# A change to a kernel

A Trainium2 kernel in raw Bass. Each change is traced through the code before it is run; then its result is given, and at the end why.

## The inputs

From the reference program:

~~~python
kernel_name = 'mk_seq_postln_d4_jaxref_r4_6b13e6'
~~~

The reference program's inputs, by name, type and shape:

~~~text
L0_attn_x: float32 [2, 1024, 1024]
L0_attn_Wqk_w: float32 [256, 1024]
L0_attn_Wqk_b: float32 [256]
L0_attn_Wv_w: float32 [128, 1024]
L0_attn_Wv_b: float32 [128]
L0_attn_Wo_w: float32 [1024, 128]
L0_attn_Wo_b: float32 [1024]
L0_ffn_up: float32 [16, 64, 256]
L0_ffn_down: float32 [16, 256, 64]
L0_ffn_perm: int32 [1024]
L1_attn_conv_w: float32 [3, 1024, 768]
L1_attn_conv_b: float32 [768]
L1_attn_wq: float32 [256, 16, 64]
L1_attn_bq: float32 [16, 64]
L1_attn_wk: float32 [256, 16, 64]
L1_attn_bk: float32 [16, 64]
L1_attn_wv: float32 [256, 16, 64]
L1_attn_bv: float32 [16, 64]
L1_attn_wo: float32 [16, 64, 256]
L1_attn_bo: float32 [256]
L1_attn_proj_w: float32 [256, 1024]
L1_attn_proj_b: float32 [1024]
L1_ffn_weight: float32 [1024, 1024]
L1_ffn_bias: float32 [1024]
L1_ffn_gate_w: float32 [8, 1024]
L1_ffn_in_channel_scale: float32 [8, 1024]
L1_ffn_out_channel_scale: float32 [8, 1024]
L2_attn_in_proj_w: float32 [1024, 4096]
L2_attn_conv_w: float32 [2048, 4]
L2_attn_conv_b: float32 [2048]
L2_attn_x_proj_w: float32 [96, 2048]
L2_attn_dt_proj_w: float32 [2048, 64]
L2_attn_dt_bias: float32 [2048]
L2_attn_A_log: float32 [2048, 16]
L2_attn_D_param: float32 [2048]
L2_attn_out_proj_w: float32 [1024, 2048]
L2_attn_dt_ln_w: float32 [64]
L2_attn_B_ln_w: float32 [16]
L2_attn_C_ln_w: float32 [16]
L2_ffn_w_packed: int32 [1024, 512]
L2_ffn_w_scales: float32 [1024, 8]
L2_ffn_perm: int32 [1024]
L2_ffn_bias: float32 [1024]
L3_attn_Wqkv: float32 [1024, 768]
L3_attn_bqkv: float32 [768]
L3_attn_Wo: float32 [256, 1024]
L3_attn_bo: float32 [1024]
L3_ffn_base_W: float32 [1024, 1024]
L3_ffn_base_b: float32 [1024]
L3_ffn_router_W: float32 [15, 1024]
L3_ffn_router_b: float32 [15]
L3_ffn_A: float32 [8, 16, 1024]
L3_ffn_B: float32 [8, 1024, 16]
L3_ffn_expert_map: int32 [15]
~~~

## The kernel

This version passes the check below. Parts that the changes do not touch are left out, as marked.

~~~python
import numpy as np
import concourse.bass as bass
from concourse import mybir
from contextlib import ExitStack
F32 = mybir.dt.float32
F32R = mybir.dt.float32r
I32 = mybir.dt.int32
U32 = mybir.dt.uint32
ACT = mybir.ActivationFunctionType
ALU = mybir.AluOpType
AX = mybir.AxisListType
P = 128
D = 1024
KT = D // P
BATCH, SEQ = 2, 1024
T = BATCH * SEQ
NT = 512
CHUNKS = T // NT
PAD = 1
def cols(X, c, shift=0):
    per = SEQ // NT
    at = PAD + (c % per) * NT + shift
    return X[:, :, c // per, at:at + NT]
class Stage:
    used = []
    def __init__(self, nc, name):
        self.nc, self.name, self.ctx, self.sems = nc, name, ExitStack(), []
# ... lines 28 to 33 left out
    def sb(self, name, shape, dt=F32):
        return self.ctx.enter_context(self.nc.sbuf_tensor(f"{self.name}_{name}", shape, dt))
    def ps(self, name, shape):
        return self.ctx.enter_context(self.nc.psum_tensor(f"{self.name}_{name}", shape, F32))
    def sem(self, name):
        self.sems.append(self.nc.alloc_semaphore(f"{self.name}_{name}"))
        return self.sems[-1]
# ... lines 41 to 44 left out
class Chain:
    def __init__(self, eng, sem):
        self.eng, self.sem, self.n = eng, sem, 0
    def link(self, ins):
        self.n += 1
        ins.then_inc(self.sem, 1)
        self.eng.wait_ge(self.sem, self.n)
class LayerNorm:
    PARTS, LAST_PARTS = 2, 4
    def __init__(self, s, K, nz=2):
        self.s, self.K, self.nz = s, K, nz
        self.z = s.sb("z", [P, nz, KT, NT]) if nz else None
        self.sq = s.sb("sq", [P, KT, NT])
        self.part = s.sb("part", [P, 4, NT])
        self.stats = s.ps("stats", [P, 2, NT])
        self.halved = s.sem("ln_halved")
        self.summed = s.sem("ln_summed")
        self.mean = s.sem("ln_mean")
        self.centred = s.sem("ln_centred")
# ... lines 64 to 70 stand in the diff
    def parts(self, i):
        n = self.LAST_PARTS if i == CHUNKS - 1 else self.PARTS
        w = KT // n
        return [slice(q * w, (q + 1) * w) for q in range(n)]
    def v_centre(self, v, i):
        v.wait_ge(self.mean, i + 1)
        for ks in self.parts(i):
            z = self.chunk(i)[:, ks]
# ... lines 79 to 86 stand in the diff
        z, a, b = self.chunk(i), self.part[:, 0:2], self.part[:, 2:4]
        if z_ok is not None:
            g.wait_ge(z_ok, i * KT + 4)
        if i:
            g.wait_ge(self.mean, i)
        g.tensor_tensor(a, z[:, 0:2], z[:, 2:4], ALU.add).then_inc(self.halved, 1)
        if z_ok is not None:
            g.wait_ge(z_ok, i * KT + 8)
        g.tensor_tensor(b, z[:, 4:6], z[:, 6:8], ALU.add).then_inc(self.halved, 1)
        g.wait_ge(self.halved, 4 * i + 2)
        g.tensor_tensor(a, a, b, ALU.add).then_inc(self.summed, 1)
    def g_sqsums(self, g, i):
        sq = self.sq
        g.wait_ge(self.squared, self.PARTS * i + 1)
        g.tensor_tensor(sq[:, 0:2], sq[:, 0:2], sq[:, 2:4], ALU.add).then_inc(self.halved, 1)
        g.wait_ge(self.squared, self.PARTS * i + 2)
        g.tensor_tensor(sq[:, 4:6], sq[:, 4:6], sq[:, 6:8], ALU.add).then_inc(self.halved, 1)
        g.wait_ge(self.halved, 4 * i + 4)
        g.tensor_tensor(sq[:, 0:2], sq[:, 0:2], sq[:, 4:6], ALU.add).then_inc(self.sqsummed, 1)
    def t_mean(self, t, i):
# ... lines 107 to 110 left out
        t.matmul(self.stats[:, 0, :], self.K.mean_w[:, :], self.part[:, 1], start=False, stop=True).then_inc(self.mean, 1)
    def t_var(self, t, i):
# ... lines 113 to 116 left out
        t.matmul(self.stats[:, 1, :], self.K.mean_w[:, :], self.sq[:, 1], start=False, stop=True).then_inc(self.var, 1)
    def t_mean_tile(self, t, m, z_ok, before):
# ... lines 119 to 122 left out
        last = t.matmul(self.stats[:, 0, :], self.K.mean_w[:, :], self.chunk(i)[:, m], start=m == 0, stop=m == KT - 1)
        if m == KT - 1:
            last.then_inc(self.mean, 1)
    def t_var_last(self, t):
        i = CHUNKS - 1
        t.wait_ge(self.done, i)
        for q, ks in enumerate(self.parts(i)):
            t.wait_ge(self.squared, self.PARTS * i + q + 1)
            for k in range(ks.start, ks.stop):
                last = t.matmul(self.stats[:, 1, :], self.K.mean_w[:, :], self.sq[:, k], start=k == 0, stop=k == KT - 1)
        last.then_inc(self.var, 1)
    def a_square(self, a, i):
        if i:
            a.wait_ge(self.var, i)
        for q, ks in enumerate(self.parts(i)):
            a.wait_ge(self.centred, self.PARTS * i + q + 1)
# ... lines 139 to 145 stand in the diff
        self.X = sb("state", [P, KT, BATCH, PAD + SEQ + PAD])
        self.mean_w = sb("mean_w", [P, P])
        self.eps = sb("eps", [P, 1])
        self.eps6 = sb("eps6", [P, 1])
        self.ident = sb("ident", [P, P])
        self.one = sb("one", [P, 1])
        self.out_stored = ctx.enter_context(nc.semaphore("out_stored"))
        with nc.semaphore("const_set") as set_, nc.Block() as block:
            @block.vector
            def _(v):
                v.memset(self.mean_w[:, :], 1.0 / D)
                v.memset(self.eps[:, :], 1e-5)
                v.memset(self.eps6[:, :], 1e-6)
                v.memset(self.one[:, :], 1.0)
                for b in range(BATCH):
                    v.memset(self.X[:, :, b, 0:PAD], 0.0)
                    v.memset(self.X[:, :, b, PAD + SEQ:], 0.0)
            @block.gpsimd
            def _(g):
                g.memset(self.ident[:, :], 0.0).then_inc(set_, 1)
# ... lines 166 to 168 left out
ACC = 4
class DenseLN:
    NZ = 2
    MEAN_AT, VAR_AT = 0, 3
    CENTRE_AT, SCALE_AT = 0, 4
    TILE_SUMS_AT = {5: (0, 1, 2), 6: (3, 4), 7: (5, 6)}
    def __init__(self, s, K, acc=ACC):
        self.s, self.K, self.ln, self.ACC = s, K, LayerNorm(s, K, self.NZ), acc
        self.acc = s.ps("acc", [P, acc, NT])
        self.acc_ready = s.sem("acc_ready")
        self.acc_free = s.sem("acc_free")
        self.v_order = s.sem("v_order")
    def t_before(self, t, i): pass
    def v_before(self, v, i): pass
    def a_before(self, a, i): pass
    def t_after(self, t, i, m): pass
    def v_after(self, v, i, m): pass
    def a_after(self, a, i): pass
    def t_start(self, t): pass
    def v_start(self, v): pass
    def a_start(self, a): pass
# ... lines 190 to 199 left out
    def tensor(self, t):
        self.t_start(t)
        for i in range(CHUNKS):
            self.t_before(t, i)
            for m in range(KT):
                n = i * KT + m
                if n >= self.ACC:
                    t.wait_ge(self.acc_free, n - self.ACC + 1)
                self.t_tile(t, i, m, self.acc[:, n % self.ACC, :]).then_inc(self.acc_ready, 1)
# ... lines 209 to 215 left out
        self.ln.t_mean_tile(t, KT - 1, self.acc_free, (CHUNKS - 1) * KT)
        self.ln.t_var_last(t)
    def v_stats(self, v, n):
        i = self.due(n, self.CENTRE_AT)
        if i is not None:
            self.ln.v_centre(v, i)
        i = self.due(n, self.SCALE_AT)
        if i is not None:
            self.ln.v_scale(v, i, self.link, cols(self.K.X, i))
    def vector(self, v):
        self.link = Chain(v, self.v_order).link
        self.v_start(v)
        for i in range(CHUNKS):
            self.v_before(v, i)
# ... lines 230 to 238 stand in the diff
        for n in range(CHUNKS * KT, (CHUNKS + 1) * KT):
            self.v_stats(v, n)
        self.ln.v_centre(v, CHUNKS - 1)
        self.ln.v_scale(v, CHUNKS - 1, self.link, cols(self.K.X, CHUNKS - 1))
    def gpsimd(self, g): pass
    def run(self, nc):
        with nc.Block() as block:
            @block.sync
            def _(e):
                self.sync(e)
            @block.gpsimd
            def _(g):
                self.gpsimd(g)
                for i in range(CHUNKS - 1):
                    self.ln.g_sums(g, i, self.acc_free if self.NZ else None)
                    self.ln.g_sqsums(g, i)
            @block.tensor
            def _(t):
                self.tensor(t)
            @block.vector
            def _(v):
# ... lines 260 to 263 left out
    def scalar(self, a):
        self.a_start(a)
        for i in range(CHUNKS):
            self.a_before(a, i)
            if i:
                self.ln.a_square(a, i - 1)
                self.ln.a_std(a, i - 1)
            self.a_after(a, i)
        self.ln.a_square(a, CHUNKS - 1)
        self.ln.a_std(a, CHUNKS - 1)
class ThinLN(DenseLN):
    NZ = 3
    MEAN_AT, VAR_AT = 3, 8
    CENTRE_AT, SCALE_AT = 3, 9
HEADS, HE = 8, 16
HD = HEADS * HE
# ... lines 280 to 284 left out
class L0Attn:
    def __init__(self, nc, K, w):
        self.nc, self.K, self.w = nc, K, w
    def project(self, s, o):
        nc, K, w = self.nc, self.K, self.w
        W = s.sb("W", [P, KT, 3 * HD])
# ... lines 291 to 293 left out
        acc = s.ps("acc", [P, 4, NT])
        vacc = s.ps("vacc", [P, 2, NT])
        idx_in, b_in = s.sem("idx_in"), s.sem("b_in")
        idx2_ok = s.sem("idx2_ok")
        w_in = [s.sem(f"w_in{k}") for k in range(KT)]
        x_in = [[s.sem(f"x_in{k}_{b_}") for b_ in range(BATCH)] for k in range(KT)]
        acc_ready, hi_ok, lo_ok = s.sem("acc_ready"), s.sem("hi_ok"), s.sem("lo_ok")
# ... lines 301 to 366 left out
    def attend(self, s, o):
        nc, K, w = self.nc, self.K, self.w
# ... lines 369 to 374 left out
        Kk = s.sb("K", [P, G, SEQ], F32R)
# ... lines 376 to 382 left out
        S = s.ps("S", [P, 2, SEQ])
# ... lines 384 to 395 left out
        with nc.Block() as block:
# ... lines 397 to 477 left out
            def _(t):
                t.wait_ge(sel_ok, 2)
                for n, (b, g) in enumerate(steps):
                    for c in range(NST):
                        h = g * G + c // 2
                        at = b * SEQ + (c % 2) * NT
# ... lines 484 to 538 left out
class L0Out(ThinLN):
    def __init__(self, s, K, w, oT):
        super().__init__(s, K)
        self.w, self.oT = w, oT
        self.idx = s.sb("idx", [P, KT], I32)
        self.rows = s.sb("rows", [P, KT, GROUPS * P + 1])
        self.W = s.sb("W", [P, GROUPS, D])
        self.tp = s.ps("tp", [P, 2, NT])
        self.idx_in = s.sem("idx_in")
        self.rows_in = [s.sem(f"rows_in{k}") for k in range(KT)]
        self.turned = s.sem("turned")
        self.w_ok = s.sem("w_ok")
# ... lines 551 to 557 left out
    def t_start(self, t):
        for k in range(KT):
            t.wait_ge(self.rows_in[k], 16)
            for g in range(GROUPS):
                n = k * GROUPS + g
                if n >= 2:
                    t.wait_ge(self.w_ok, n - 1)
                t.transpose(self.tp[:, n % 2, 0:P], self.rows[:, k, g * P:(g + 1) * P], self.K.ident[:, :]).then_inc(self.turned, 1)
        t.wait_ge(self.w_ok, KT * GROUPS)
    def a_start(self, a):
        for k in range(KT):
            for g in range(GROUPS):
                n = k * GROUPS + g
                a.wait_ge(self.turned, n + 1)
                a.activation(self.W[:, g, k * P:(k + 1) * P], self.tp[:, n % 2, 0:P], ACT.Copy).then_inc(self.w_ok, 1)
    def v_start(self, v):
        for k in range(KT):
            v.wait_ge(self.rows_in[k], 16)
# ... lines 576 to 579 left out
    def v_tile(self, v, i, m, acc, z, x):
        return v.scalar_tensor_tensor(z, acc, self.rows[:, m, GROUPS * P:], x, ALU.add, ALU.add)
# ... lines 582 to 587 left out
            o.hi = s1.sb("hi", [P, 2, T], F32R)
            o.lo = s1.sb("lo", [P, 2, T], F32R)
# ... lines 590 to 611 left out
    def __init__(self, s, K, w):
        super().__init__(s, K, acc=2)
        self.w = w
        self.up = s.sb("up", [P, KT, 2, self.M])
        self.down = s.sb("down", [P, self.H, self.MT, self.DH])
        self.g = s.sb("g", [P, 2, 2, self.MT, NT])
        self.ups = s.ps("ups", [P, 2, self.MT, NT])
        self.zeroed = s.sem("zeroed")
        self.up_in = s.sem("up_in")
        self.down_in = s.sem("down_in")
        self.up_ready = s.sem("up_ready")
        self.g_ok = s.sem("g_ok")
# ... lines 624 to 640 left out
    def t_start(self, t):
        t.wait_ge(self.zeroed, 2)
        t.wait_ge(self.up_in, 32)
        self.t_up(t, 0)
        t.wait_ge(self.down_in, 16)
# ... lines 646 to 655 left out
    def v_tile(self, v, i, m, acc, z, x):
        return v.tensor_tensor(z, acc, x, ALU.add)
# ... lines 658 to 671 left out
def unpermute(nc, K, w, scratch):
    with Stage(nc, "unperm") as s:
# ... lines 674 to 678 left out
        with nc.Block() as block:
# ... lines 680 to 692 left out
            def _(e):
                e.dma_start(idx[:, :], w["perm"]).then_inc(idx_in, 16)
                rows = scratch.rearrange("(k p b) t -> b p k t", p=P, b=BATCH)
# ... lines 696 to 699 left out
def l0_ffn(nc, K, w):
    with Stage(nc, "l0ffn") as s:
        L0Ffn(s, K, w).run(nc)
    scratch = nc.dram_tensor("l0_state_rows", (D * BATCH, SEQ), F32, kind="Internal").ap()
# ... lines 704 to 711 left out
BLK = 128
UNIT = 256
MASKED = -1.0e9
def conv(nc, K, w, qkv):
# ... lines 716 to 719 left out
    with Stage(nc, "l1conv") as s:
# ... lines 721 to 727 left out
        acc = s.ps("acc", [P, 2, 4, HALF])
        w_in = [s.sem(f"w_in{j}") for j in range(2)]
        mid_in = s.sem("mid_in")
        b_in = s.sem("b_in")
# ... lines 732 to 735 left out
        moved, parted, acc_free = s.sem("moved"), s.sem("parted"), s.sem("acc_free")
# ... lines 737 to 828 left out
def block_attention(nc, K, w, qkv):
    UNITS = T // UNIT
    HH = 8
    STEPS = UNIT // BLK * (BHEADS // HH)
    place = [(h % 2) * (HH // 2) + h // 2 for h in range(HH)]
    with Stage(nc, "l1att") as s:
# ... lines 835 to 843 left out
        S = s.sb("S", [P, 2, HH, BLK])
# ... lines 845 to 847 left out
        sc = s.ps("sc", [P, HH, BLK])
        tp = s.ps("tp", [P, HH, BLK])
        op = s.ps("op", [P, HH // 2, BLK])
        w_in = s.sem("w_in")
# ... lines 852 to 854 left out
        shifted, exped, p_ok = s.sem("shifted"), s.sem("exped"), s.sem("p_ok")
        turned, pt_ok = s.sem("turned"), s.sem("pt_ok")
# ... lines 857 to 861 left out
        with nc.Block() as block:
# ... lines 863 to 873 left out
            def _(t):
# ... lines 875 to 891 left out
                for u in range(UNITS):
                    at = u * UNIT
# ... lines 894 to 954 left out
            def _(a):
# ... lines 956 to 967 left out
                for u in range(UNITS):
# ... lines 969 to 977 left out
                    for st in range(STEPS):
# ... lines 979 to 983 left out
                        a.activation(PT[:, n % 2], tp[:, :, :], ACT.Copy).then_inc(pt_ok, 1)
# ... lines 985 to 993 left out
class L1Proj(ThinLN):
    def __init__(self, s, K, w, o):
        super().__init__(s, K)
        self.w, self.o = w, o
        self.W = s.sb("W", [P, WK, D])
        self.b = s.sb("b", [P, KT])
        self.w_in, self.b_in = s.sem("w_in"), s.sem("b_in")
    def sync(self, e):
        e.dma_start(self.W[:, :, :], self.w["proj_w"]).then_inc(self.w_in, 16)
        e.dma_start(self.b[:, :], self.w["proj_b"]).then_inc(self.b_in, 16)
    def v_start(self, v):
        v.wait_ge(self.b_in, 16)
    def t_start(self, t):
        t.wait_ge(self.w_in, 16)
# ... lines 1008 to 1011 left out
    def v_tile(self, v, i, m, acc, z, x):
        return v.scalar_tensor_tensor(z, acc, self.b[:, m:m + 1], x, ALU.add, ALU.add)
# ... lines 1014 to 1022 left out
def host_l1attn(i):
    cw = i['L1_attn_conv_w']
    return dict(conv_w=cw.reshape(3, KT, P, 6, P).transpose(3, 2, 0, 1, 4), conv_b=i['L1_attn_conv_b'].reshape(6, P).T,
        wq=pk(i['L1_attn_wq'].reshape(W3, HW), WK), wk=pk(i['L1_attn_wk'].reshape(W3, HW), WK), wv=pk(i['L1_attn_wv'].reshape(W3, HW), WK),
        bq=i['L1_attn_bq'].reshape(8, P).T, bk=i['L1_attn_bk'].reshape(8, P).T, bv=i['L1_attn_bv'].reshape(8, P).T,
        wo=pk(i['L1_attn_wo'].reshape(HW, W3), 8), bo=i['L1_attn_bo'].reshape(2, P).T,
# ... lines 1029 to 1048 stand in the diff
        self.probs = s.sem("probs")
# ... lines 1050 to 1073 stand in the diff
        link(v.tensor_reduce(self.row[:, 0, :], lg, AX.X, ALU.max))
        v.tensor_tensor(self.p[:, :, :], lg, self.row[:, 0, :, None].to_broadcast([P, QT, E]),
                        ALU.subtract).then_inc(self.shifted, 1)
    def a_exp(self, a, j):
        a.wait_ge(self.shifted, j + 1)
        a.activation(self.p[:, :, :], self.p[:, :, :], ACT.Exp).then_inc(self.exped, 1)
# ... lines 1080 to 1088 stand in the diff
        link(v.tensor_tensor(self.p[:, :, :], self.p[:, :, :], r, ALU.mult))
        for q in range(QT):
            link(v.max(self.best[:, q, :], self.p[:, q, :]))
        for q in range(QT):
            link(v.match_replace(out=self.rest[:, q, :], in_to_replace=self.best[:, q, :], in_values=self.p[:, q, :], imm_value=0.0))
# ... lines 1094 to 1199 stand in the diff
        a.wait_ge(self.outsc, n + 1)
        if n >= 2:
            a.wait_ge(self.acc_free, n - 1)
        a.activation(self.os[:, n % 2, :], self.scaleps[:, 1, :], ACT.Copy).then_inc(self.os_ok, 1)
# ... lines 1204 to 1226 stand in the diff
    with Stage(nc, "l1ffn") as s:
        L1Ffn(s, K, w).run(nc)
def fm(w, cols_=None):
    return np.ascontiguousarray(w.reshape(KT, P, -1).transpose(1, 0, 2))
def host_l1ffn(i):
    return dict(gate=fm(i['L1_ffn_gate_w'].T), bias=i['L1_ffn_bias'].reshape(8,128).T, in_channel=i['L1_ffn_in_channel_scale'],
        out_channel=i['L1_ffn_out_channel_scale'], weight_T=i['L1_ffn_weight'].T)
class L3Ffn(DenseLN):
# ... lines 1235 to 1241 stand in the diff
        self.A = s.sb("A", [P, KT, P])
        self.B = s.sb("B", [P, D])
        self.b = s.sb("b", [P, KT])
# ... lines 1245 to 1250 left out
        self.loraps = s.ps("loraps", [P, 2, NT])
        self.w_in = [s.sem(f"w_in{k}") for k in range(KT)]
        self.small_in = s.sem("small_in")
# ... lines 1254 to 1260 left out
    def sync(self, e):
        e.dma_start(self.r.gate[:, :, :], self.w["router"]).then_inc(self.r.gate_in, 16)
        e.dma_start(self.r.gate_b[:, :], self.w["router_b"].to_broadcast([P, self.N])).then_inc(self.r.gate_in, 16)
        e.dma_start(self.b[:, :], self.w["base_b"]).then_inc(self.small_in, 16)
        e.dma_start(self.map_i[:, :], self.w["expert_map"]).then_inc(self.small_in, 16)
        e.dma_start(self.A[:, :, :], self.w["A"]).then_inc(self.ab_in, 16)
        e.dma_start(self.B[:, :], self.w["B"]).then_inc(self.ab_in, 16)
        for k in range(KT):
            e.dma_start(self.W[:, k, :], self.w["base_T"][k * P:(k + 1) * P, :]).then_inc(self.w_in[k], 16)
    def gpsimd(self, g):
# ... lines 1271 to 1278 stand in the diff
        t.wait_ge(self.spread_ok, 1)
    def v_start(self, v):
        v.wait_ge(self.small_in, 32)
        v.wait_ge(self.r.gate_in, 32)
        v.wait_ge(self.iota_ok, 1)
        self.link(v.tensor_copy(self.map[:, :], self.map_i[:, :]))
        v.wait_ge(self.r.zeroed, 2)
        v.tensor_scalar(self.spread[0:self.N, :], self.expert[:, :], self.map[:, 0:1], None, ALU.is_equal).then_inc(self.spread_ok, 1)
        self.r.v_first(v, self.link)
    def t_before(self, t, i):
        t.wait_ge(self.r.rT_ready, i + 1)
        if i:
            t.wait_ge(self.er_ok, i)
            t.wait_ge(self.hw_ok, i)
        t.matmul(self.loraps[:, 0, :], self.spread[:, :], self.r.rT[:, i % 2, :], start=True, stop=True).then_inc(self.er, 1)
        x = cols(self.K.X, i)
        for k in range(KT):
            last = t.matmul(self.loraps[:, 1, :], self.A[:, k, :], x[:, k, :], start=k == 0, stop=k == KT - 1)
        last.then_inc(self.h, 1)
    def a_before(self, a, i):
        a.wait_ge(self.er, i + 1)
# ... lines 1300 to 1308 stand in the diff
        if i >= 2:
            v.wait_ge(self.acc_ready, (i - 1) * KT)
        v.tensor_tensor(self.hw[:, i % 2, :], self.loraps[:, 1, :], self.w_er[:, :], ALU.mult).then_inc(self.hw_ok, 1)
    def t_tile(self, t, i, m, acc):
        x = cols(self.K.X, i)
        for k in range(KT):
            if i == m == 0:
                t.wait_ge(self.w_in[k], 16)
            t.matmul(acc, self.W[:, k, m * P:(m + 1) * P], x[:, k, :], start=k == 0, stop=False)
        if m == 0:
            t.wait_ge(self.hw_ok, i + 1)
        return t.matmul(acc, self.B[:, m * P:(m + 1) * P], self.hw[:, i % 2, :], start=False, stop=True)
    def v_tile(self, v, i, m, acc, z, x):
# ... lines 1322 to 1337 stand in the diff
def host_l3ffn(i):
    return dict(router=fm(i['L3_ffn_router_W'].T), router_b=i['L3_ffn_router_b'].reshape(1,15), base_b=i['L3_ffn_base_b'].reshape(8,128).T,
        expert_map=i['L3_ffn_expert_map'].reshape(15,1), A=fm(i['L3_ffn_A'].reshape(128,1024).T), B=i['L3_ffn_B'].transpose(0,2,1).reshape(128,1024),
        base_T=i['L3_ffn_base_W'].T)
DIN = 2048
CT = DIN // P
NS = 16
R = 64
TAP = 4
# ... lines 1347 to 1349 left out
def l2_inproj(nc, K, w, xc_dram, ssm_dram):
    with Stage(nc, "l2in") as s:
        W = s.sb("W", [P, 2, KT, P])
# ... lines 1353 to 1360 left out
        sq = s.sb("sq", [P, CHUNKS, NT])
        rs = s.sb("rs", [P, CHUNKS, NT])
        acc = s.ps("acc", [P, 4, NT])
        ssm = s.ps("ssm", [P, CHUNKS, NT])
        w_in = [s.sem(f"w_in{j}") for j in range(2)]
        small_in = s.sem("small_in")
        meanw_ok, pad_ok = s.sem("meanw_ok"), s.sem("pad_ok")
        acc_ready, xp_ok = s.sem("acc_ready"), s.sem("xp_ok")
# ... lines 1369 to 1372 left out
        with nc.Block() as block:
            @block.sync
            def _(e):
                for j in range(2):
                    e.dma_start(W[:, j], w["in_x"][j]).then_inc(w_in[j], 16)
                for dst, name in ((cw, "conv_w"), (cb, "conv_b"), (lnw, "ln_w"), (Wx, "x_proj")):
                    e.dma_start(dst[:], w[name]).then_inc(small_in, 16)
# ... lines 1380 to 1430 left out
            def _(a):
# ... lines 1432 to 1439 left out
                for ct in range(CT):
                    for i in range(CHUNKS):
# ... lines 1442 to 1446 left out
                        at = TAP - 1 + h * NT
# ... lines 1448 to 1475 left out
SGR = 2
NSG = NS // SGR
# ... lines 1478 to 1480 left out
class OutProj:
    def __init__(self, s, K, w, y_dram, y_out, acc):
        self.K, self.w, self.y_dram, self.y_out, self.acc = K, w, y_dram, y_out, acc
        self.RING = 3
        self.W = s.sb("oW", [P, self.RING, PIECE, P])
        self.y = s.sb("oy", [P, self.RING, PIECE, NT])
        self.landed = [s.sem(f"o_in{j}") for j in range(self.RING)]
        self.used = s.sem("o_used")
        self.ready = s.sem("o_ready")
        self.added = s.sem("o_added")
# ... lines 1491 to 1513 left out
    def add(self, v, tile):
# ... lines 1515 to 1518 left out
def l2_scan(nc, K, w, xc_dram, ssm_dram, y_dram):
    SLOTS = 6
    BANKS = 5
    LEAD = 3
    with Stage(nc, "l2scan") as s:
# ... lines 1524 to 1543 left out
        small_in = s.sem("small_in")
# ... lines 1545 to 1550 left out
        b_in = [s.sem(f"b_in{g}") for g in range(NSG)]
# ... lines 1552 to 1588 left out
        def runs(st):
            at = st * SGR % BANKS
# ... lines 1591 to 1593 left out
        with nc.Block() as block:
            @block.sync
            def _(e):
# ... lines 1597 to 1610 left out
                def rows(dst, at, c, sem):
# ... lines 1612 to 1720 left out
            def _(a):
# ... lines 1722 to 1739 left out
                def gate(q):
# ... lines 1741 to 1809 left out
            def _(v):
# ... lines 1811 to 1823 left out
                def finish(q):
# ... lines 1825 to 1829 left out
                    v.tensor_tensor(z, z, yp[:, :], ALU.mult).then_inc(y_ok, 1)
                pre_c(0)
                pre_dt(0)
                for st in range(STEPS):
# ... lines 1834 to 1837 left out
                    if not first(q):
                        if kind(st) == "Y":
                            v.wait_ge(carried_v, carries("Y", st - CT * NSG))
                        else:
                            v.wait_ge(carried_g, carries("W", st - CT * NSG))
# ... lines 1843 to 1849 left out
                    if kind(st) == "Y":
# ... lines 1851 to 1857 left out
                        for js, src in runs(st):
                            last = v.tensor_tensor(hs[:, js], src, Cb[:, g * SGR + js.start:g * SGR + js.stop, :], ALU.mult)
# ... lines 1860 to 1866 left out
                    if g == 5 and q >= CT and q % 2 == 1:
                        proj.add(v, (q - CT) // 2)
                finish(ITEMS - 1)
class L2Out(DenseLN):
    NZ = 0
    LAST = CHUNKS - 1
    TILE_SUMS_AT = {6: (0, 1, 2, 3, 4), 7: (5, 6)}
    def __init__(self, s, K, w, y_dram):
        super().__init__(s, K)
        self.w, self.y_dram = w, y_dram
        self.W = s.sb("W", [P, 3, CT, P])
        self.y = s.sb("y", [P, CT, NT])
        self.w_in = [s.sem(f"w_in{j}") for j in range(3)]
        self.y_in = s.sem("y_in")
    def sync(self, e):
        def load_w(m):
            e.dma_start(self.W[:, m % 3], self.w["out_w"][m]).then_inc(self.w_in[m % 3], 16)
# ... lines 1884 to 1887 left out
        for m in range(3, KT):
            e.wait_ge(self.acc_ready, m - 2)
            load_w(m)
    def tensor(self, t):
        t.wait_ge(self.y_in, 16)
        for m in range(KT):
            t.wait_ge(self.w_in[m % 3], 16 * (m // 3 + 1))
            if m >= self.ACC:
                t.wait_ge(self.acc_free, m - self.ACC + 1)
            for k in range(CT):
                last = t.matmul(self.acc[:, m % self.ACC, :], self.W[:, m % 3, k, :], self.y[:, k, :], start=k == 0, stop=k == CT - 1)
            last.then_inc(self.acc_ready, 1)
# ... lines 1900 to 1905 left out
    def vector(self, v):
        link = Chain(v, self.v_order).link
        for m in range(KT):
            v.wait_ge(self.acc_ready, m + 1)
            x = self.ln.chunk(self.LAST)[:, m, :]
            v.tensor_tensor(x, self.acc[:, m % self.ACC, :], x, ALU.add).then_inc(self.acc_free, 1)
# ... lines 1912 to 1916 left out
    def scalar(self, a):
        for i in range(CHUNKS):
            self.ln.a_square(a, i)
            self.ln.a_std(a, i)
def l2_attn(nc, K, w):
    xc_dram = nc.dram_tensor("l2_xc", (CT, P, T), F32, kind="Internal").ap()
    ssm_dram = nc.dram_tensor("l2_ssm", (P, T), F32, kind="Internal").ap()
    y_dram = nc.dram_tensor("l2_y", (CT, P, T), F32, kind="Internal").ap()
# ... lines 1925 to 1928 left out
def host_l2attn(i):
# ... lines 1930 to 1938 left out
    chan = lambda a: a.reshape(CT, P, -1).transpose(1, 0, 2)
    return dict(in_x=tile(wi[:, :DIN]), in_z=tile(wi[:, DIN:]), conv_w=chan(i['L2_attn_conv_w']), conv_b=chan(i['L2_attn_conv_b'])[..., 0],
        ln_w=lnw, x_proj=chan(xpw), dt_proj=dtp, A_log=chan(i['L2_attn_A_log']), dt_bias=chan(i['L2_attn_dt_bias'])[..., 0],
        D=chan(i['L2_attn_D_param'])[..., 0], out_w=i['L2_attn_out_proj_w'].T.reshape(CT, P, KT, P).transpose(2, 1, 0, 3))
GS = 128
def unpack_l2_weights(nc, w_packed_T, w_scales_T, perm2, scratch):
    HT = D // 2 // P
    with Stage(nc, "unpack") as s:
        packed = s.sb("packed", [P, 2, D], I32)
        scale = s.sb("scale", [P, 2, D])
# ... lines 1949 to 1992 left out
class L2Ffn(DenseLN):
    def __init__(self, s, K, w_rows, bias):
        super().__init__(s, K)
        self.W = s.sb("W", [P, KT, D])
        self.b = s.sb("b", [P, KT])
        self.w_rows, self.bias = w_rows, bias
        self.w_in = [s.sem(f"w_in{k}") for k in range(KT)]
        self.b_in = s.sem("b_in")
# ... lines 2001 to 2004 left out
    def v_start(self, v):
        v.wait_ge(self.b_in, 16)
# ... lines 2007 to 2013 left out
    def v_tile(self, v, i, m, acc, z, x):
        return v.scalar_tensor_tensor(z, acc, self.b[:, m:m + 1], x, ALU.add, ALU.add)
def l2_ffn(nc, K, w):
    scratch = nc.dram_tensor("l2_rows", (D, D), F32, kind="Internal").ap()
# ... lines 2018 to 2023 left out
DA = D // 4
DK = DA // P
QTS = SEQ // P
def l3_project(nc, K, w, qk, vt):
    with Stage(nc, "l3proj") as s:
        W = s.sb("W", [P, KT, 3 * DA])
        b = s.sb("b", [P, 2 * DK])
        acc = s.ps("acc", [P, 4, NT])
        vacc = s.ps("vacc", [P, 2, NT])
        w_in = [s.sem(f"w_in{k}") for k in range(KT)]
        b_in = s.sem("b_in")
        acc_ready, acc_ok, v_ready, v_ok = (s.sem(x) for x in ("acc_ready", "acc_ok", "v_ready", "v_ok"))
# ... lines 2036 to 2075 left out
def l3_attend(nc, K, w, qk, vt, oT):
    with Stage(nc, "l3att") as s:
        bv = s.sb("bv", [P, DK])
        E = s.sb("E", [P, 2, SEQ])
        PT = s.sb("PT", [P, 2, QTS, P])
        row = s.sb("row", [P, 2, 4])
        S = s.ps("S", [P, 2, NT])
# ... lines 2083 to 2085 left out
        sc, nm, exped, e_ok, turned, pt_ok, op_ready, o_ok = (
            s.sem(x) for x in ("sc", "nm", "exped", "e_ok", "turned", "pt_ok", "op_ready", "o_ok"))
# ... lines 2088 to 2162 left out
class L3Out(ThinLN):
    def __init__(self, s, K, w, o):
        super().__init__(s, K)
        self.w, self.o = w, o
        self.W = s.sb("W", [P, DK, D])
        self.b = s.sb("b", [P, KT])
        self.w_in, self.b_in = s.sem("w_in"), s.sem("b_in")
# ... lines 2170 to 2172 left out
    def v_start(self, v):
        v.wait_ge(self.b_in, 16)
    def t_start(self, t):
        t.wait_ge(self.w_in, 16)
# ... lines 2177 to 2180 left out
    def v_tile(self, v, i, m, acc, z, x):
        return v.scalar_tensor_tensor(z, acc, self.b[:, m:m + 1], x, ALU.add, ALU.add)
# ... lines 2183 to 2197 left out
def store_state(nc, K, out):
    with nc.Block() as block:
        @block.sync
        def _(e):
            rows = out.rearrange("(k p) (b t) -> b p k t", p=P, b=BATCH)
# ... lines 2203 to 2208 left out
        K = Consts(nc, ctx)
# ... lines 2210 to 2247 left out
~~~

## The check

Each version is built for the chip and then run in the instruction-level simulator with its race detector on. The run must end, and the outputs must be finite and agree with the reference within bounds. A version can fail by a data race, a semaphore race, a deadlock, NaN or inf, wrong values, a read of memory that it has not written, or a refusal by the build. The simulator fills memory that was never written with NaN and refuses most reads of bytes that still belong to an earlier tile.

## Change 1, to the kernel above

~~~diff
--- before.py
+++ after.py
@@ -64,7 +64,8 @@
         self.squared = s.sem("ln_squared")
         self.sqsummed = s.sem("ln_sqsummed")
         self.var = s.sem("ln_var")
-        self.stdok = s.sem("ln_std")
+        self.logged = s.sem("ln_logged")
+        self.rstdok = s.sem("ln_rstd")
         self.done = s.sem("ln_done")
     def chunk(self, i):
         return self.z[:, i % self.nz] if self.nz else cols(self.K.X, i)
@@ -79,8 +80,7 @@
             m = self.stats[:, 0:1, :].to_broadcast([P, ks.stop - ks.start, NT])
             v.tensor_tensor(z, z, m, ALU.subtract).then_inc(self.centred, 1)
     def v_scale(self, v, i, link, out):
-        v.wait_ge(self.stdok, i + 1)
-        link(v.reciprocal(self.stats[:, 1, :], self.stats[:, 1, :]))
+        v.wait_ge(self.rstdok, i + 1)
         r = self.stats[:, 1:2, :].to_broadcast([P, KT, NT])
         v.tensor_tensor(out, self.chunk(i), r, ALU.mult).then_inc(self.done, 1)
     def g_sums(self, g, i, z_ok):
@@ -139,7 +139,9 @@
             a.activation(self.sq[:, ks], self.chunk(i)[:, ks], ACT.Square).then_inc(self.squared, 1)
     def a_std(self, a, i):
         a.wait_ge(self.var, i + 1)
-        a.activation(self.stats[:, 1, :], self.stats[:, 1, :], ACT.Sqrt, bias=self.K.eps[:, :]).then_inc(self.stdok, 1)
+        a.activation(self.stats[:, 1, :], self.stats[:, 1, :], ACT.Ln, bias=self.K.eps[:, :]).then_inc(self.logged, 1)
+        a.wait_ge(self.logged, i + 1)
+        a.activation(self.stats[:, 1, :], self.stats[:, 1, :], ACT.Exp, scale=-0.5).then_inc(self.rstdok, 1)
 class Consts:
     def __init__(self, nc, ctx):
         sb = lambda n, s: ctx.enter_context(nc.sbuf_tensor(n, s, F32))
@@ -230,9 +232,9 @@
             for m in range(KT):
                 n = i * KT + m
                 v.wait_ge(self.acc_ready, n + 1)
-                if m == 0 and i >= self.NZ:
+                if self.NZ and m == 0 and i >= self.NZ:
                     v.wait_ge(self.ln.done, i - self.NZ + 1)
-                self.v_tile(v, i, m, self.acc[:, n % self.ACC, :], self.ln.z[:, i % self.NZ, m, :],
+                self.v_tile(v, i, m, self.acc[:, n % self.ACC, :], self.ln.chunk(i)[:, m, :],
                             cols(self.K.X, i)[:, m, :]).then_inc(self.acc_free, 1)
                 self.v_stats(v, n)
                 self.v_after(v, i, m)
@@ -1029,20 +1031,22 @@
         proj_w=pk(i['L1_attn_proj_w'], 2), proj_b=i['L1_attn_proj_b'].reshape(8, P).T)
 QT = NT // P
 class Router:
-    def __init__(self, s, K, E, rT_used, top=None):
-        self.s, self.K, self.E, self.top = s, K, E, top
+    def __init__(self, s, K, E, rT_used, top=None, stack=False, lgT=None):
+        self.s, self.K, self.E, self.top, self.stack = s, K, E, top, stack
         self.gate = s.sb("gate", [P, KT, E])
         self.gate_b = s.sb("gate_b", [P, E]) if top else None
+        self.lgT = s.sb("lgT", [E, NT])[:, :] if lgT is None else lgT
         self.p = s.sb("p", [P, QT, E])
-        self.kept = s.sb("kept", [P, QT, E])
-        self.rest = s.sb("rest", [P, QT, E])
-        self.best = s.sb("best", [P, QT, 8])
+        self.kept = s.sb("kept", [P, QT, P if stack else E])
+        self.rest = s.sb("rest", [P, QT, E]) if top else None
+        self.best = s.sb("best", [P, QT, 8]) if top else None
         self.row = s.sb("row", [P, 2, QT])
-        self.rT = s.sb("rT", [P, 2, NT])
+        self.rT = s.sb("rT", [P, 2, NT], F32R if stack else F32)
         self.ps = s.ps("router", [P, NT])
-        self.psT = s.ps("routerT", [E, NT])
         self.gate_in = s.sem("gate_in")
         self.zeroed = s.sem("zeroed")
+        self.scored = s.sem("scored")
+        self.lgT_ok = s.sem("lgT_ok")
         self.logits = s.sem("logits")
         self.shifted = s.sem("shifted")
         self.exped = s.sem("exped")
@@ -1050,24 +1054,32 @@
         self.turned = s.sem("turned")
         self.rT_ready = s.sem("rT_ready")
         self.rT_used = rT_used
-    def t_logits(self, t, j):
+    def t_score(self, t, j):
         if j == 0:
             t.wait_ge(self.gate_in, 16 * (2 if self.top else 1))
         else:
-            t.wait_ge(self.shifted, j)
+            t.wait_ge(self.rT_ready, j)
         x = cols(self.K.X, j)
+        for k in range(KT):
+            last = t.matmul(self.ps[0:self.E, :], self.gate[:, k, :], x[:, k, :], start=k == 0, stop=k == KT - 1)
+        last.then_inc(self.scored, 1)
+    def a_lgT(self, a, j):
+        a.wait_ge(self.scored, j + 1)
+        if j:
+            a.wait_ge(self.logits, j)
+        a.activation(self.lgT, self.ps[0:self.E, :], ACT.Copy).then_inc(self.lgT_ok, 1)
+    def t_logits(self, t, j):
+        t.wait_ge(self.lgT_ok, j + 1)
         for q in range(QT):
-            for k in range(KT):
-                last = t.matmul(self.ps[:, q * self.E:(q + 1) * self.E], x[:, k, q * P:(q + 1) * P], self.gate[:, k, :],
-                                start=k == 0, stop=k == KT - 1)
+            last = t.transpose(self.ps[:, q * self.E:(q + 1) * self.E], self.lgT[:, q * P:(q + 1) * P], self.K.ident[0:self.E, 0:self.E])
         last.then_inc(self.logits, 1)
     def v_shift(self, v, j, link):
         E = self.E
         v.wait_ge(self.logits, j + 1)
-        if j:
-            v.wait_ge(self.turned, j)
         lg = self.ps[:, 0:QT * E].rearrange("p (q e) -> p q e", e=E)
         if self.top:
+            if j:
+                v.wait_ge(self.turned, j)
             v_b = self.gate_b[:, None, :].to_broadcast([P, QT, E])
             link(v.tensor_tensor(self.rest[:, :, :], lg, v_b, ALU.add))
             lg = self.rest[:, :, :]
@@ -1080,9 +1092,17 @@
     def v_probs(self, v, j, link):
         E = self.E
         v.wait_ge(self.exped, j + 1)
+        if j:
+            v.wait_ge(self.turned, j)
         link(v.tensor_reduce(self.row[:, 0, :], self.p[:, :, :], AX.X, ALU.add))
         link(v.reciprocal(self.row[:, 1, :], self.row[:, 0, :]))
         r = self.row[:, 1, :, None].to_broadcast([P, QT, E])
+        if self.stack:
+            four = self.kept[:, :, :].rearrange("p q (j e) -> p q j e", j=4)
+            for q4 in range(4):
+                last = v.tensor_tensor(four[:, :, q4, 0:E], self.p[:, :, :], r, ALU.mult)
+            last.then_inc(self.probs, 1)
+            return
         if not self.top:
             v.tensor_tensor(self.kept[:, :, :], self.p[:, :, :], r, ALU.mult).then_inc(self.probs, 1)
             return
@@ -1094,106 +1114,142 @@
         v.tensor_tensor(self.kept[:, :, :], self.p[:, :, :], self.rest[:, :, :], ALU.subtract).then_inc(self.probs, 1)
     def t_turn(self, t, j):
         t.wait_ge(self.probs, j + 1)
-        if j:
-            t.wait_ge(self.rT_ready, j)
+        rows = P if self.stack else self.E
         for q in range(QT):
-            last = t.transpose(self.psT[0:self.E, q * P:(q + 1) * P], self.kept[:, q, :], self.K.ident[:, :])
+            last = t.transpose(self.ps[0:rows, q * P:(q + 1) * P], self.kept[:, q, :], self.K.ident[:, :])
         last.then_inc(self.turned, 1)
-    def v_rT(self, v, j):
+    def v_rT(self, v, j, link):
         v.wait_ge(self.turned, j + 1)
         if j >= 2:
             v.wait_ge(self.rT_used, (j - 1) * KT)
-        v.tensor_copy(self.rT[0:self.E, j % 2, :], self.psT[0:self.E, :]).then_inc(self.rT_ready, 1)
-    def t_after(self, t, i, m):
-        if i + 1 < CHUNKS and m == 1:
-            self.t_logits(t, i + 1)
-        if i + 1 < CHUNKS and m == 4:
-            self.t_turn(t, i + 1)
-    def v_after(self, v, i, m, link):
-        if i + 1 < CHUNKS and m == 1:
-            self.v_shift(v, i + 1, link)
-        if i + 1 < CHUNKS and m == 2:
-            self.v_probs(v, i + 1, link)
-        if i + 1 < CHUNKS and m == 4:
-            self.v_rT(v, i + 1)
+        if not self.stack:
+            v.tensor_copy(self.rT[0:self.E, j % 2, :], self.ps[0:self.E, :]).then_inc(self.rT_ready, 1)
+            return
+        link(v.tensor_copy(self.rT[:, j % 2, :], self.ps[:, :]))
+        for at in (32, 96):
+            part = self.rT[at:at + 32, j % 2, :]
+            last = v.tensor_tensor(part, self.ps[at:at + 32, :], part.bitcast(F32), ALU.subtract)
+        last.then_inc(self.rT_ready, 1)
     def g_zero(self, g, operand):
-        g.memset(self.rT[:, :, :], 0.0).then_inc(self.zeroed, 1)
+        g.memset(self.kept[:, :, :] if self.stack else self.rT[:, :, :], 0.0).then_inc(self.zeroed, 1)
         g.memset(operand, 0.0).then_inc(self.zeroed, 1)
     def v_first(self, v, link):
         v.wait_ge(self.zeroed, 2)
         self.v_shift(v, 0, link)
         self.v_probs(v, 0, link)
-        self.v_rT(v, 0)
+        self.v_rT(v, 0, link)
     def t_first(self, t):
+        self.t_score(t, 0)
         self.t_logits(t, 0)
         self.t_turn(t, 0)
 class L1Ffn(DenseLN):
     E = 8
+    NZ = 0
+    SCALE_AT = 4
     def __init__(self, s, K, w):
-        super().__init__(s, K, acc=2)
+        super().__init__(s, K, acc=3)
         self.w = w
-        self.r = Router(s, K, self.E, self.acc_ready)
-        self.W = s.sb("W", [P, KT, D])
+        self.xf = s.sb("xf", [P, 2, NT])
+        self.r = Router(s, K, self.E, self.acc_ready, stack=True, lgT=self.xf[0:self.E, 0, :])
+        self.W = s.sb("W", [P, KT, D], F32R)
         self.b = s.sb("b", [P, KT])
-        self.chan = s.sb("chan", [P, 2, D])
-        self.xs = s.sb("xs", [P, KT, NT])
+        self.chan = s.sb("chan", [P, 2, D], F32R)
+        self.stage = self.ln.sq[:, :, :].rearrange("p (a h) t -> p a (h t)", a=4)
+        self.raw = self.stage[:, 0:2]
+        self.hi = s.sb("hi", [P, 2, KT, NT], F32R)
+        self.lo = s.sb("lo", [P, 2, KT, NT], F32R)
         self.os = s.sb("os", [P, 2, NT])
         self.scaleps = s.ps("scaleps", [P, 2, NT])
         self.w_in = [s.sem(f"w_in{k}") for k in range(KT)]
-        self.small_in = s.sem("small_in")
+        self.b_in = s.sem("b_in")
+        self.raw_in = s.sem("raw_in")
+        self.chan_hi, self.chan_lo = s.sem("chan_hi"), s.sem("chan_lo")
         self.signed = s.sem("signed")
         self.insc = s.sem("insc")
-        self.xs_ok = s.sem("xs_ok")
+        self.xf_ok, self.hi_ok, self.lo_ok = s.sem("xf_ok"), s.sem("hi_ok"), s.sem("lo_ok")
         self.outsc = s.sem("outsc")
         self.os_ok = s.sem("os_ok")
     def sync(self, e):
         e.dma_start(self.r.gate[:, :, :], self.w["gate"]).then_inc(self.r.gate_in, 16)
-        e.dma_start(self.b[:, :], self.w["bias"]).then_inc(self.small_in, 16)
+        e.dma_start(self.b[:, :], self.w["bias"]).then_inc(self.b_in, 16)
         e.wait_ge(self.r.zeroed, 2)
-        e.dma_start(self.chan[0:self.E, 0, :], self.w["in_channel"]).then_inc(self.small_in, 16)
-        e.dma_start(self.chan[0:self.E, 1, :], self.w["out_channel"]).then_inc(self.small_in, 16)
+        for at in range(0, P, 32):
+            for a, name in enumerate(("in_channel", "out_channel")):
+                e.dma_start(self.raw[at:at + self.E, a, :], self.w[name]).then_inc(self.raw_in, 16)
         for k in range(KT):
-            e.dma_start(self.W[:, k, :], self.w["weight_T"][k * P:(k + 1) * P, :]).then_inc(self.w_in[k], 16)
+            if k == 2:
+                e.wait_ge(self.chan_lo, 1)
+            if k >= 4:
+                e.wait_ge(self.signed, k - 3)
+            e.dma_start(self.stage[:, (k + 2) % 4], self.w["weight_T"][k * P:(k + 1) * P, :]).then_inc(self.w_in[k], 16)
     def gpsimd(self, g):
-        self.r.g_zero(g, self.chan[:, :, :])
+        self.r.g_zero(g, self.raw)
+    def t_scale(self, t, i, k):
+        n = i * KT + k
+        if k == 0:
+            t.wait_ge(self.r.rT_ready, i + 1)
+        if n == 0:
+            t.wait_ge(self.chan_lo, 1)
+        else:
+            t.wait_ge(self.xf_ok, n)
+        t.matmul(self.scaleps[:, 0, :], self.chan[:, 0, k * P:(k + 1) * P], self.r.rT[:, i % 2, :],
+                 start=True, stop=True).then_inc(self.insc, 1)
+    def v_product(self, v, i, k):
+        v.wait_ge(self.insc, i * KT + k + 1)
+        if i or k >= 2:
+            v.wait_ge(self.lo_ok, i * KT + k - 1)
+        v.tensor_tensor(self.xf[:, k % 2, :], cols(self.K.X, i)[:, k, :], self.scaleps[:, 0, :], ALU.mult).then_inc(self.xf_ok, 1)
+    def a_hi(self, a, i, k):
+        a.wait_ge(self.xf_ok, i * KT + k + 1)
+        if k == 0 and i >= 2:
+            a.wait_ge(self.acc_ready, (i - 1) * KT)
+        a.activation(self.hi[:, i % 2, k, :], self.xf[:, k % 2, :], ACT.Copy).then_inc(self.hi_ok, 1)
+    def v_lo(self, v, i, k):
+        v.wait_ge(self.hi_ok, i * KT + k + 1)
+        v.tensor_tensor(self.lo[:, i % 2, k, :], self.xf[:, k % 2, :], self.hi[:, i % 2, k, :].bitcast(F32), ALU.subtract).then_inc(self.lo_ok, 1)
+    def t_start(self, t):
+        self.r.t_first(t)
+        for k in range(KT):
+            self.t_scale(t, 0, k)
+    def v_start(self, v):
+        v.wait_ge(self.chan_hi, 1)
+        v.wait_ge(self.raw_in, 16 * 8)
+        v.tensor_tensor(self.chan[64:P], self.raw[64:P], self.chan[64:P].bitcast(F32), ALU.subtract).then_inc(self.chan_lo, 1)
+        self.r.v_first(v, self.link)
+        for k in range(KT):
+            self.v_product(v, 0, k)
+            if k:
+                self.v_lo(v, 0, k - 1)
+        self.v_lo(v, 0, KT - 1)
+        v.wait_ge(self.b_in, 16)
     def a_start(self, a):
+        a.wait_ge(self.raw_in, 16 * 8)
+        a.activation(self.chan[:, :, :], self.raw, ACT.Copy).then_inc(self.chan_hi, 1)
+        self.r.a_lgT(a, 0)
         self.r.a_exp(a, 0)
         for k in range(KT):
             a.wait_ge(self.w_in[k], 16)
-            a.activation(self.W[:, k, :], self.W[:, k, :], ACT.Sign).then_inc(self.signed, 1)
-    def t_start(self, t):
-        self.r.t_first(t)
-        t.wait_ge(self.small_in, 48)
-    def v_start(self, v):
-        v.wait_ge(self.small_in, 48)
-        self.r.v_first(v, self.link)
-    def t_before(self, t, i):
-        t.wait_ge(self.r.rT_ready, i + 1)
-        for m in range(KT):
-            if i or m:
-                t.wait_ge(self.xs_ok, i * KT + m)
-            t.matmul(self.scaleps[:, 0, :], self.chan[:, 0, m * P:(m + 1) * P], self.r.rT[:, i % 2, :],
-                     start=True, stop=True).then_inc(self.insc, 1)
-    def v_before(self, v, i):
-        x = cols(self.K.X, i)
-        if i:
-            v.wait_ge(self.acc_ready, i * KT)
-        for m in range(KT):
-            v.wait_ge(self.insc, i * KT + m + 1)
-            v.tensor_tensor(self.xs[:, m, :], x[:, m, :], self.scaleps[:, 0, :], ALU.mult).then_inc(self.xs_ok, 1)
+            a.activation(self.W[:, k, :], self.stage[:, (k + 2) % 4], ACT.Sign).then_inc(self.signed, 1)
+            self.a_hi(a, 0, k)
     def t_tile(self, t, i, m, acc):
         n = i * KT + m
+        ahead = 2 * (m - 4) if m >= 4 and i + 1 < CHUNKS else None
+        if ahead is not None:
+            self.t_scale(t, i + 1, ahead)
         if n:
             t.wait_ge(self.os_ok, n)
-        sc = t.matmul(self.scaleps[:, 1, :], self.chan[:, 1, m * P:(m + 1) * P], self.r.rT[:, i % 2, :],
-                      start=True, stop=True)
-        sc.then_inc(self.outsc, 1)
+        t.matmul(self.scaleps[:, 1, :], self.chan[:, 1, m * P:(m + 1) * P], self.r.rT[:, i % 2, :],
+                 start=True, stop=True).then_inc(self.outsc, 1)
         for k in range(KT):
             if n == 0:
                 t.wait_ge(self.signed, k + 1)
             if m == 0:
-                t.wait_ge(self.xs_ok, i * KT + k + 1)
-            last = t.matmul(acc, self.W[:, k, m * P:(m + 1) * P], self.xs[:, k, :], start=k == 0, stop=k == KT - 1)
+                t.wait_ge(self.lo_ok, i * KT + k + 1)
+            if k == KT // 2 and ahead is not None:
+                self.t_scale(t, i + 1, ahead + 1)
+            W = self.W[:, k, m * P:(m + 1) * P]
+            t.matmul(acc, W, self.hi[:, i % 2, k, :], start=k == 0, stop=False)
+            last = t.matmul(acc, W, self.lo[:, i % 2, k, :], start=False, stop=k == KT - 1)
         return last
     def a_os(self, a, i, m):
         n = i * KT + m
@@ -1204,23 +1260,49 @@
     def v_tile(self, v, i, m, acc, z, x):
         n = i * KT + m
         v.wait_ge(self.os_ok, n + 1)
-        self.link(v.tensor_tensor(z, acc, self.os[:, n % 2, :], ALU.mult))
-        return v.scalar_tensor_tensor(z, z, self.b[:, m:m + 1], x, ALU.add, ALU.add)
+        os = self.os[:, n % 2, :]
+        self.link(v.tensor_tensor(os, acc, os, ALU.mult))
+        return v.scalar_tensor_tensor(x, os, self.b[:, m:m + 1], x, ALU.add, ALU.add)
     def t_after(self, t, i, m):
-        self.r.t_after(t, i, m)
+        if i + 1 < CHUNKS:
+            if m == 0:
+                self.r.t_score(t, i + 1)
+            if m == 1:
+                self.r.t_logits(t, i + 1)
+            if m == 2:
+                self.r.t_turn(t, i + 1)
     def v_after(self, v, i, m):
-        self.r.v_after(v, i, m, self.link)
+        if i + 1 < CHUNKS:
+            if m == 1:
+                self.r.v_shift(v, i + 1, self.link)
+                self.r.v_probs(v, i + 1, self.link)
+            if m == 2:
+                self.r.v_rT(v, i + 1, self.link)
+            if 3 <= m < 7:
+                for k in (2 * (m - 3), 2 * (m - 3) + 1):
+                    self.v_product(v, i + 1, k)
+                    if k:
+                        self.v_lo(v, i + 1, k - 1)
+            if m == 7:
+                self.v_lo(v, i + 1, KT - 1)
     def scalar(self, a):
         self.a_start(a)
         for i in range(CHUNKS):
+            more = i + 1 < CHUNKS
             for m in range(KT):
                 self.a_os(a, i, m)
+                if more and m == 1:
+                    a.wait_ge(self.lo_ok, (i + 1) * KT)
+                    self.r.a_lgT(a, i + 1)
                 if i and m == 1:
                     self.ln.a_square(a, i - 1)
-                if i + 1 < CHUNKS and m == 3:
+                if more and m == 2:
                     self.r.a_exp(a, i + 1)
-                if i and m == 4:
+                if i and m == 3:
                     self.ln.a_std(a, i - 1)
+                if more and m >= 4:
+                    for k in (2 * (m - 4), 2 * (m - 4) + 1):
+                        self.a_hi(a, i + 1, k)
         self.ln.a_square(a, CHUNKS - 1)
         self.ln.a_std(a, CHUNKS - 1)
 def l1_ffn(nc, K, w):
@@ -1235,7 +1317,7 @@
     N, E, R = 15, 8, 16
     SCALING = 2.0
     def __init__(self, s, K, w):
-        super().__init__(s, K, acc=2)
+        super().__init__(s, K, acc=3)
         self.w = w
         self.r = Router(s, K, self.N, self.acc_ready, top=8)
         self.W = s.sb("W", [P, KT, D])
@@ -1271,8 +1353,6 @@
         self.r.g_zero(g, self.spread[:, :])
         g.iota(self.expert[:, :], pattern=[[1, self.E], [0, self.R]], base=0, channel_multiplier=0,
                allow_small_or_imprecise_dtypes=True).then_inc(self.iota_ok, 1)
-    def a_start(self, a):
-        self.r.a_exp(a, 0)
     def t_start(self, t):
         self.r.t_first(t)
         t.wait_ge(self.ab_in, 32)
@@ -1300,9 +1380,21 @@
         if i:
             a.wait_ge(self.hw_ok, i)
         a.activation(self.w_er[:, :], self.loraps[:, 0, :], ACT.Copy, scale=self.SCALING).then_inc(self.er_ok, 1)
-    def a_after(self, a, i):
-        if i + 1 < CHUNKS:
-            self.r.a_exp(a, i + 1)
+    def scalar(self, a):
+        self.r.a_lgT(a, 0)
+        self.r.a_exp(a, 0)
+        for i in range(CHUNKS):
+            self.a_before(a, i)
+            if i:
+                self.ln.a_square(a, i - 1)
+            if i + 1 < CHUNKS:
+                self.r.a_lgT(a, i + 1)
+            if i:
+                self.ln.a_std(a, i - 1)
+            if i + 1 < CHUNKS:
+                self.r.a_exp(a, i + 1)
+        self.ln.a_square(a, CHUNKS - 1)
+        self.ln.a_std(a, CHUNKS - 1)
     def v_before(self, v, i):
         v.wait_ge(self.h, i + 1)
         v.wait_ge(self.er_ok, i + 1)
@@ -1322,16 +1414,18 @@
         return v.scalar_tensor_tensor(z, acc, self.b[:, m:m + 1], x, ALU.add, ALU.add)
     def t_after(self, t, i, m):
         if i + 1 < CHUNKS and m == 1:
+            self.r.t_score(t, i + 1)
+        if i + 1 < CHUNKS and m == 2:
             self.r.t_logits(t, i + 1)
         if i + 1 < CHUNKS and m == 7:
             self.r.t_turn(t, i + 1)
     def v_after(self, v, i, m):
-        if i + 1 < CHUNKS and m == 1:
+        if i + 1 < CHUNKS and m == 2:
             self.r.v_shift(v, i + 1, self.link)
         if i + 1 < CHUNKS and m == 6:
             self.r.v_probs(v, i + 1, self.link)
         if i + 1 < CHUNKS and m == 7:
-            self.r.v_rT(v, i + 1)
+            self.r.v_rT(v, i + 1, self.link)
 def l3_ffn(nc, K, w):
     with Stage(nc, "l3ffn") as s:
         L3Ffn(s, K, w).run(nc)
~~~

### Trace

1. Hunks in order.
- LayerNorm: `stdok` becomes `logged` and `rstdok`; `v_scale` drops the reciprocal; `a_std` is Ln then Exp with scale -0.5, in place on `stats[:, 1]`.
- DenseLN.vector: z becomes `chunk(i)`, the done wait is guarded by `self.NZ`.
- Router: `lgT`, `stack`, no `psT`; `ps` holds scores, logits and the turned probabilities in one bank. `rT` is F32R when stacked.
- L1Ffn: NZ = 0, acc=3, F32R W/chan/hi/lo, staging in `ln.sq`, `xf` ring of 2.
- L3Ffn: acc=3, own `scalar`, router steps at other m.

2. PSUM banks. L1Ffn: stats 2, acc 3, router 1, scaleps 2 = 8. L3Ffn: stats 2, acc 3, router 1, loraps 2 = 8. Both fit exactly.

3. SBUF for L1Ffn, bytes per partition. State: 8*2*1026*4 = 65664. Consts: mean_w 512, ident 512, three small ones 12. LN: sq 16384, part 8192. xf 4096. Router: gate 256, p 128, kept 4*128*4 = 2048, row 32, rT 4096. W 32768, b 32, chan 8192, hi 32768, lo 32768, os 4096. Sum: 65664+1036 = 66700; +24576 = 91276; +4096 = 95372; +6560 = 101932; +32768+32+8192 = 142924; +65536 = 208460; +4096 = 212556. The usable size is about 208 KiB = 212992. The remainder is a few hundred bytes, before any alignment padding. Ten or so tensors below 32 bytes could add perhaps 28 bytes each (eps, eps6, one: 84), which stays under that. `lgT` is passed as a slice of xf, so it costs nothing. The tight total looks tuned to the limit; it fits.

4. LN arithmetic. Ln(var + eps), then exp(-0.5 * that) = rstd. `a.wait_ge(self.logged, i + 1)` separates the pair. Ln of a positive number is finite. `v_scale` multiplies by stats[:,1] after rstdok. Next t_var waits: its lines are left out, while `t_var_last` has `t.wait_ge(self.done, i)`. `a_std` is called once per i everywhere, L2Out included. Exp error of 165 ULP is about 1e-5 relative, small. Does every other reader of `stdok` vanish? Printed lines show none.

5. NZ = 0 in DenseLN: `self.ln.z[...]` is gone, and `i % self.NZ` is no longer evaluated. `LayerNorm(s, K, 0)` makes chunk = cols(X, i). v_tile writes x in place. g_sums gets z_ok None: `self.acc_free if self.NZ else None`. Then for chunk i GpSimd reads z[:, 0:4] with only `mean` waited for i > 0. What makes it wait for v_tile's writes in L1Ffn? For i = 0 with z_ok None there is no wait at all before `g.tensor_tensor(a, z[:, 0:2], z[:, 2:4], ALU.add)`. L1Ffn.gpsimd only runs `g_zero`. So GpSimd would read X chunk 0 while the Vector engine later writes it, with nothing between them.

6. Is that `run` overridden? The printed `run` is DenseLN's and L1Ffn shows no other `run`; the diff's L1Ffn section defines no `run`. L1Ffn's former NZ was 2, inherited, so it passed acc_free. The class attribute now is `NZ = 0`. The printed `self.ln.g_sums(g, i, self.acc_free if self.NZ else None)` therefore gives None. L2Out uses NZ = 0 legitimately, since its chunks 0 to 2 are complete before the stage (its tile loop writes only LAST).

7. Trace trip i = 0 of L1Ffn. Pool: two memsets, then reads X tiles 0..7 of chunk 0 into part, halved 1, 2, then summed 1. Nothing orders these reads after v_tile(0, m), which waits acc_ready, os_ok. In time, Pool finishes about when the weights are still landing (weights, router, first tiles take tens of microseconds). So part holds sums of the old X, prior to the FFN addition. Does any wait order Pool's reads before Vector's write? Vector `v_start` waits `zeroed` 2, incremented before the reads; acc_ready and os_ok do not descend from `halved` or `summed`. The write of X[:, 0] chunk 0 is after acc_ready 1, with no path from Pool's sums. So read and write are unordered: a race. t_mean(0) waits summed and then runs whichever data came.

8. Trip i = 1: `g.wait_ge(self.mean, 1)`, plus g_sqsums(0) which waits `squared`. Squared 0 comes after centred 0 on Vector, at n = 8 + CENTRE_AT = 8, i.e. after v_tile(1, 0). The sums then read chunk 1 tiles 0..7 while Vector is writing tiles 1..7. That is again a race, of a read against in-place writes. i = 2 is alike.

9. Values. Were no race reported, the mean would be that of old X (near zero after a LayerNorm), and the output would be off by the FFN's mean. The detector should speak first.

10. Remaining places. The staging: `stage` slot (k+2)%4 puts k = 0, 1 in slots 2, 3 and k = 2, 3 in raw's 0, 1 after chan_lo 1; chan_hi precedes chan_lo. k = 4 reuses slot 2 after signed 1. Closed by `e.wait_ge(self.signed, k - 3)`. `ln.sq` is first squared behind the wait for `centred`, which follows the first tile's waits for `signed`, when all signed are done.

11. Router bank: score j waits rT_ready j, a_lgT waits scored, transposes wait lgT_ok, which follows the read. t_turn waits probs, which follows v_shift's reads via exped. v_rT reads then releases. For L1 j = 0, a_lgT writes xf slot 0 before v_product writes it; v_product waits insc, downstream of rT_ready and thus logits. For j+1, `a.wait_ge(self.lo_ok, (i + 1) * KT)` frees xf. Closed.

12. Stacked precision: kept has four copies at 32-column groups, rT holds hi in groups 0, 2 and lo in 1, 3; chan hi in 0-63 and lo in 64-127. All four products appear. In-partition starts 32 and 96 are equal for the operands. `chan[64:P]` subtract is on one start. Fine.

13. Deadlock probe in L1: at i = 0, m = 4, t_scale(1, 0) waits rT_ready 2 and xf_ok 8; Vector makes rT at m = 2 from a turn at t's m = 2. t_scale(1, 1) inside tile 4 waits xf_ok 9, given by v_product(1, 0) in v_after(0, 3), which needs acc_ready 4 only. a_hi(1, 0) on ACT comes after a_os(0, 4), whose outsc is issued before tile 4's middle. Vector at m = 3 does v_lo(1, 0), needing that a_hi: reached. Closed.

14. Weighing: the riskiest item is the GpSimd sums in L1Ffn with z_ok None, reading X[chunk 0] with no ordering against v_tile's in-place write. It holds on every schedule as an unordered pair, and is met in the first chunk, before wrong values reach the output. The forecast is a data race, with wrong values the next candidate.

Verdict before the run: it fails with a data race (chance of passing: 5 in 100).

### Result

The version failed with a data race.

~~~text
RaceCondition: Single-core race (core 0)
WRITE(state) without proper synchronization with prior op READ(state) which is Pool instruction #131, but this WRITE is only synchronized with Pool instructions through #130.
Prior Instruction I-8598 :  PL TensorTensor out=[dt.float32@l1ffn_part_set:[[2048, 128], [1, 1024]]] in=[dt.float32@state_set+1:[[16416, 128], [2052, 2], [1, 512]], dt.float32@state_set+4105:[[16416, 128], [2052, 2], [1, 512]]] op=AluOpType.add  update:S[l1ffn_ln_halved]++1
Current Instruction I-9539 : DVE TensorScalarPtr wait:S[l1ffn_v_order]>=5 out=[dt.float32@state_set+1:[[16416, 128], [1, 512]]] in=[dt.float32@l1ffn_os_set:[[1024, 128], [1, 512]], dt.float32@l1ffn_b_set:[[8, 128], [1, 1]], dt.float32@state_set+1:[[16416, 128], [1, 512]]] op0=AluOpType.add reverse0=False op1=AluOpType.add reverse1=False apply_transpose=False is_tensor_scalar_addr=False is_scalar_tensor_tensor=True is_tensor_tensor_scan=False negate_second_output=False  update:S[l1ffn_acc_free]++1
~~~

## Trying a fix

Steps 5 to 7 found it: I-8598, Pool #131, reads `state_set+1` and `+4105`, chunk 0; I-9539, Vector, writes `state_set+1` in `v_tile`. `NZ = 0` turned `z_ok` to None. A flag must restore `acc_free` here and spare `L2Out`, whose chunks 0 to 2 were complete beforehand.

~~~diff
--- before.py
+++ after.py
@@ -171,4 +171,5 @@
 ACC = 4
 class DenseLN:
+    SUMS_FOLLOW_TILES = True
     NZ = 2
     MEAN_AT, VAR_AT = 0, 3
@@ -253,5 +254,5 @@
                 self.gpsimd(g)
                 for i in range(CHUNKS - 1):
-                    self.ln.g_sums(g, i, self.acc_free if self.NZ else None)
+                    self.ln.g_sums(g, i, self.acc_free if self.SUMS_FOLLOW_TILES else None)
                     self.ln.g_sqsums(g, i)
             @block.tensor
@@ -1963,4 +1964,5 @@
                 finish(ITEMS - 1)
 class L2Out(DenseLN):
+    SUMS_FOLLOW_TILES = False
     NZ = 0
     LAST = CHUNKS - 1
~~~

`L1Ffn` inherits the true flag, so Pool waits for `acc_free` at `i * KT + 4` and `i * KT + 8` and reads only finished tiles; `v_centre` follows through `summed` and `mean`. `L2Out` keeps None, so its count of eight releases is never asked for more. No memory is added. Vector releases tile 7 before it waits for the mean, so no cycle appears. What remains is a second fault in the new staging or router, hidden so far. Chance of passing: 84 in 100.

The patched version passed the check.

The run confirms that `L1Ffn`'s in-place stage passes once Pool waits for `acc_free` again, and it showed no second fault; the patched version was not run on a chip. The patch cures the fault and gives up nothing of the change. The flag keeps `L2Out` at None as before. That `v_centre` follows through `summed` and `mean` rests on left-out lines of `t_mean`. That chunks 0 to 2 are complete before `L2Out` rests on partly left-out code of `OutProj` and `l2_scan`; the printed `L2Out.vector` shows only that its tile loop writes the last chunk.

## Why change 1 failed

Pool and Vector are ordered only by semaphores, as the Trainium skill's overview of the architecture says of any two engines; the code and the message decide the rest. Before the change, `NZ = 2` made the unchanged `run` line pass `acc_free`, and `v_tile` wrote to `z`. A chip would be harmed: Pool can sum the old state, giving a wrong mean (not run).

The trace in hindsight. The forecast was right. Steps 5 to 7 decided it.

Step 3 is false in "Ten or so tensors below 32 bytes": only `eps`, `eps6` and `one` are, as its own 84 assumes; `row` and `b` are exactly 32. The total of 212556 recounts correctly.

Step 13 is too narrow in "needs acc_ready 4 only": `v_tile(0, 3)` also waits for `os_ok` 4, and `v_product(1, 0)` waits for `insc` 9 and `lo_ok` 7. All are given earlier, so its conclusion stands. Step 7's timing of Pool against the weights is a guess, and "t_mean(0) waits summed" rests on left-out lines. Step 8 rests on the unseen `due`. The chunk 1 race of step 8 and the wrong mean of step 9 are absent from the patched version. The pass settles the space and bank doubts, and the deadlock doubt for the simulator only.

To carry over. When a class flag such as `NZ` is changed to make a stage work in place, find every other expression that tests the flag, and check that none of them drops a wait which the new in-place writes need.
